# A change to a kernel

A Trainium2 kernel in raw Bass. Each change is traced through the code before it is run; then its result is given, and at the end why.

## The inputs

From the reference program:

~~~python
kernel_name = 'mk_seq_preln_d4_jaxref_r8_07a5ff'
~~~

The reference program's inputs, by name, type and shape:

~~~text
L0_attn_x: float32 [16, 256, 128]
L0_attn_Wqkv: float32 [384, 128]
L0_attn_Wproj: float32 [128, 128]
L0_attn_bproj: float32 [128]
L0_ffn_w_gate: int32 [384, 128]
L0_ffn_w_up: int32 [384, 128]
L0_ffn_w_down: int32 [128, 384]
L1_attn_Wqkv: float32 [128, 384]
L1_attn_bqkv: float32 [384]
L1_attn_Wout: float32 [128, 128]
L1_attn_bout: float32 [128]
L1_ffn_router_w: float32 [16, 128]
L1_ffn_correction_bias: float32 [16]
L1_ffn_gate_w: float32 [16, 128, 32]
L1_ffn_up_w: float32 [16, 128, 32]
L1_ffn_down_w: float32 [16, 32, 128]
L1_ffn_shared_gate_w: float32 [256, 128]
L1_ffn_shared_up_w: float32 [256, 128]
L1_ffn_shared_down_w: float32 [128, 256]
L2_attn_in_proj_w: float32 [128, 128]
L2_attn_conv_w: float32 [128, 1, 4]
L2_attn_conv_b: float32 [128]
L2_attn_W_q: float32 [128, 128]
L2_attn_W_k: float32 [128, 128]
L2_attn_W_v: float32 [128, 128]
L2_attn_W_alpha: float32 [128, 128]
L2_attn_b_alpha: float32 [128]
L2_attn_W_beta: float32 [128, 128]
L2_attn_b_beta: float32 [128]
L2_attn_out_proj_w: float32 [128, 128]
L2_ffn_W1: float32 [512, 128]
L2_ffn_b1: float32 [512]
L2_ffn_W2: float32 [128, 512]
L2_ffn_b2: float32 [128]
L3_attn_Wr: float32 [128, 2]
L3_attn_br: float32 [2]
L3_attn_step_bias: float32 [3]
L3_attn_ln1_g: float32 [128]
L3_attn_ln1_b: float32 [128]
L3_attn_ln2_g: float32 [128]
L3_attn_ln2_b: float32 [128]
L3_attn_ls1: float32 [128]
L3_attn_ls2: float32 [128]
L3_attn_Wqkv: float32 [128, 384]
L3_attn_Wout: float32 [128, 128]
L3_attn_Wgate: float32 [128, 128]
L3_attn_Win_ssm: float32 [128, 256]
L3_attn_conv_w: float32 [128, 1, 4]
L3_attn_conv_b: float32 [128]
L3_attn_Wout_ssm: float32 [128, 128]
L3_attn_Wg: float32 [128, 8]
L3_attn_W1: float32 [8, 128, 256]
L3_attn_W2: float32 [8, 256, 128]
L3_attn_W3: float32 [8, 128, 256]
L3_ffn_router_kernel_DE: float32 [128, 8]
L3_ffn_kernel_gating_EDF: float32 [8, 128, 256]
L3_ffn_kernel_up_EDF: float32 [8, 128, 256]
L3_ffn_kernel_down_EFD: float32 [8, 256, 128]
~~~

## The kernel

This version passes the check below. Parts that the changes do not touch are left out, as marked.

~~~python
from contextlib import ExitStack
import numpy as np
import concourse.bass as bass
from concourse import mybir
F32 = mybir.dt.float32
F32R = mybir.dt.float32r
BF16 = mybir.dt.bfloat16
I32 = mybir.dt.int32
ALU = mybir.AluOpType
ACT = mybir.ActivationFunctionType
AX = mybir.AxisListType
P = 128
BATCH, T, C = 16, 256, 128
TILES = BATCH * T // P
BLK = 512
NBLK = BATCH * T // BLK
H, HD = 16, 8
LN_EPS = 1e-5
BIG = 1e30
ROWS, SORTED = BATCH * T, 2 * TILES + 7
PIECES = 12
# ... lines 22 to 38 left out
class Signal:
    def __init__(self, sem, per, base):
        self.sem, self.per, self.base = sem, per, base
    def at(self, it, k=None):
# ... lines 43 to 54 left out
class Kernel:
# ... lines 56 to 60 left out
        self.ps = ctx.enter_context(nc.psum_tensor("ps", [P, 8, 512], F32))
# ... lines 62 to 66 left out
        self.scr2 = self.sb("scr2", [P, 9728])
# ... lines 68 to 71 left out
        at = 4096
# ... lines 73 to 100 left out
    def signals(self, blocks, **per):
        found = {}
        for name, n in per.items():
            if name not in self.events:
                self.events[name] = [self.sem(name), 1 if name in PRIMED else 0]
            sem, base = self.events[name]
            found[name] = Signal(sem, n, base)
# ... lines 108 to 110 left out
        at, views = 0, {}
# ... lines 112 to 116 left out
    def carve(self, *shapes, base=None):
        out, at = [], 0
        base = self.scr if base is None else base
        for s in shapes:
            n = int(np.prod(s))
            v = base[:, at:at + n]
            if len(s) == 2:
                v = v.rearrange("p (a b) -> p a b", b=s[1])
            elif len(s) == 3:
                v = v.rearrange("p (a b c) -> p a b c", b=s[1], c=s[2])
            elif len(s) == 4:
                v = v.rearrange("p (a b c d) -> p a b c d", b=s[1], c=s[2], d=s[3])
            out.append(v)
            at += n
        assert at <= base.shape[1], (at, base.shape)
        return out
# ... lines 133 to 148 left out
class Norm:
    lag = ()
    def __init__(self, k, tiles, bank, router=None, tail_t=None, scale=None, shift=None, src=None, natural=None):
        self.k, self.J, self.bank, self.router, self.tail_t = k, tiles, bank, router, tail_t
        self.scale, self.shift, self.src, self.natural = scale, shift, src, natural
# ... lines 154 to 171 left out
    def normalise(self, dve, it):
        k = self.k
        dve.wait_ge(self.e["rstd_ready"].sem, self.e["rstd_ready"].at(it))
        if begun(it):
            dve.wait_ge(self.e["turned"].sem, self.e["turned"].at(it - 1))
# ... lines 177 to 190 left out
    def pool_keep(self, pool, it):
        k = self.k
        pool.wait_ge(self.e["xt_ready"].sem, self.e["xt_ready"].at(it))
        k.step(pool)
        pool.tensor_copy(k.XT[:, bass.ts(it, self.J * P)], self.tail_t).then_inc(self.e["kept"].sem, 1)
# ... lines 196 to 199 left out
    def pe(self, pe, it):
        k = self.k
        pe.wait_ge(self.e["xn_ready"].sem, self.e["xn_ready"].at(it))
        if begun(it):
            pe.wait_ge(self.e["xt_ready"].sem, self.e["xt_ready"].at(it - 1))
        for j in range(self.J):
            ins = pe.transpose(k.ps[:, self.bank, j * P:(j + 1) * P], self.out(it, j), k.w["const"]["ident"])
        ins.then_inc(self.e["turned"].sem, 1)
    def pe_route(self, pe, it):
        k = self.k
        pe.wait_ge(self.e["xt_ready"].sem, self.e["xt_ready"].at(it))
# ... lines 211 to 217 left out
    def act(self, act, it):
        k = self.k
        act.wait_ge(self.e["turned"].sem, self.e["turned"].at(it))
        src = k.ps[:, self.bank, 0:self.J * P]
        if self.router is not None:
            if begun(it) and self.natural is None:
                act.wait_ge(self.e["kept"].sem, self.e["kept"].at(it - 1))
# ... lines 225 to 229 left out
        if self.scale is None:
            act.activation(dst, src, ACT.Copy).then_inc(self.e["xt_ready"].sem, 1)
        else:
            act.activation(dst, src, ACT.Identity, bias=self.shift, scale=self.scale).then_inc(self.e["xt_ready"].sem, 1)
# ... lines 234 to 240 left out
class TwiceNorm(Norm):
    lag = (1, 1, 2)
    def __init__(self, k, bank, scale, shift, once):
        super().__init__(k, 4, bank, scale=scale, shift=shift)
        self.once = once
        self.mv2, self.vare2, self.rstd2, self.twice, self.var2 = k.carve((2, 4, 2), (2, 4), (2, 4), (2, 4), (4,),
                                                                          base=k.scr[:, 4000:4100])
# ... lines 248 to 270 left out
    def normalise(self, dve, it):
        k, h = self.k, it % 2
        dve.wait_ge(self.e["rstd_ready"].sem, self.e["rstd_ready"].at(it))
        if it:
            dve.wait_ge(self.e["turned"].sem, self.e["turned"].at(it - 1))
# ... lines 276 to 296 left out
class AheadNorm(Norm):
# ... lines 298 to 310 left out
    def normalise(self, dve, it):
        k, h = self.k, it % 2
        dve.wait_ge(self.e["rstd_ready"].sem, self.e["rstd_ready"].at(it))
        if it:
            dve.wait_ge(self.e["turned"].sem, self.e["turned"].at(it - 1))
# ... lines 316 to 356 left out
    k.add_phase(sp=sp, pool=pool, dve=dve, act=act, pe=pe)
def phase_linear_attention(k):
    nc, ps, w, cst = k.nc, k.ps, k.w["l0"], k.w["const"]
# ... lines 360 to 363 left out
        (512,), (512,), (512,), (512,), (2, 512), (4, 128), (4, 129), (2, 144), (4, 16), (4, 128), (512,), base=k.scr2)
# ... lines 365 to 370 left out
    def there(it):
        return 0 <= it < NBLK
    def wait(eng, name, it):
        if there(it):
            eng.wait_ge(e[name].sem, e[name].at(it))
# ... lines 376 to 387 left out
    def pe(pe):
# ... lines 389 to 408 left out
        def uses(b):
# ... lines 410 to 415 left out
            ins.then_inc(e["out_ready"].sem, 1)
        def turn(c):
            wait(pe, "norm_ready", c)
            if there(c - 2):
                pe.wait_ge(ln.e["xt_ready"].sem, ln.e["xt_ready"].at(c - 2))
            for j in range(4):
                ins = pe.transpose(ps[:, 6, j * P:(j + 1) * P], o[:, j, :], cst["ident"])
            ins.then_inc(e["o_turned"].sem, 1)
        def project(c):
            wait(pe, "oT_kept", c)
            wait(pe, "proj_read", c - 1)
            for j in range(4):
                ins = pe.matmul(ps[:, 7, j * P:(j + 1) * P], oT[:, j * P:(j + 1) * P], w["wproj"], start=True, stop=True)
            ins.then_inc(e["proj_ready"].sem, 1)
# ... lines 430 to 444 left out
    def act(act):
# ... lines 446 to 452 left out
        for it in range(NBLK + 3):
            if there(it):
                feature(it, eq, rq, ps[:, 0, :], "q_ready", "q_read", "phq_ready")
            if there(it - 2):
                wait(act, "o_turned", it - 2)
                wait(act, "proj_ready", it - 3)
                act.activation(oT, ps[:, 6, :], ACT.Copy).then_inc(e["oT_kept"].sem, 1)
            if there(it):
# ... lines 461 to 463 left out
                act.activation(vb[:, :, 0:128].rearrange("p (b t) c -> p b t c", b=2), kpart(128),
                               ACT.Copy).then_inc(e["v_ready"].sem, 1)
            if there(it - 3):
                ln.act(act, it - 3)
    def dve(dve):
        dve.wait_ge(k.arrive["l0"], 16)
        def features(a):
            wait(dve, "q_read", a)
            wait(dve, "out_ready", a - 2)
# ... lines 473 to 477 left out
        def blocks(b):
            wait(dve, "prod_ready", b)
            wait(dve, "out_ready", b - 1)
# ... lines 481 to 485 left out
        def divide(c):
            wait(dve, "out_ready", c)
# ... lines 488 to 553 left out
def phase_ffn(k, w, chunks, per_y, func=ACT.Silu, b1=None, routed=0, comb=None, finish=None, ln=None,
              pre=None, store=None, consts=None, begin=None, beside=None, opening=None):
    nc, ps = k.nc, k.ps
# ... lines 557 to 561 left out
    sil, hT, acc, hu, tmp = k.carve((2, 512), (2, 512), (4, 128), (512,), (4, 128))
    gate, up, down = w
    lag = ln.lag if ln else ()
    wide = k.region[:, 0:8 * BLK].rearrange("p (b c n) -> p b c n", b=2, c=4)
    read, normed, turned, routes = (1, 4, 6, 8) if outs > 1 else (-1, 1, 2, 4)
    def pe(pe):
        if pre:
            pre(pe)
        def gu(it, c):
            if c >= 2:
                pe.wait_ge(e["h_ready"].sem, e["h_ready"].at(it, c - 1))
            else:
                if begun(it):
                    pe.wait_ge(e["h_ready"].sem, e["h_ready"].at(it - 1, chunks - 1 + c))
# ... lines 576 to 586 left out
            ins.then_inc(e["gu_ready"].sem, 1)
            if c < routed:
                pe.wait_ge(e["widened"].sem, e["widened"].at(it, c + 1))
                for j in range(4):
                    ins = pe.matmul(ps[:, 6, j * P:(j + 1) * P], wide[:, it % 2, c, j * P:(j + 1) * P],
                                    k.w["const"]["ident"], start=True, stop=True)
                ins.then_inc(e["spread"].sem, 1)
        def dn(it, c):
            y = c // per_y
            pe.wait_ge(e["h_ready"].sem, e["h_ready"].at(it, c + 1))
# ... lines 597 to 602 left out
            for j in range(4):
                ins = pe.matmul(ps[:, 4 + y % 2, j * P:(j + 1) * P], hT[:, c % 2, j * P:(j + 1) * P],
                                down[:, c * P:(c + 1) * P], start=(c % per_y == 0 and j == 0),
                                stop=(c % per_y == per_y - 1), skip_group_check=True)
            ins.then_inc(e["down_done"].sem, 1)
        def body(it, late):
# ... lines 609 to 611 left out
            for c in range(2, chunks):
                gu(it, c)
                dn(it, c - 1)
                if c == turned:
# ... lines 616 to 636 left out
    def act(act):
        def one(it, c):
            act.wait_ge(e["gu_ready"].sem, e["gu_ready"].at(it, c + 1))
            if gated:
                if c >= 2:
                    act.wait_ge(e["h_ready"].sem, e["h_ready"].at(it, c - 1))
                else:
                    if begun(it):
                        act.wait_ge(e["h_ready"].sem, e["h_ready"].at(it - 1, chunks - 1 + c))
                act.activation(sil[:, c % 2, :], ps[:, 2 * (c % 2), :], func).then_inc(e["act_ready"].sem, 1)
            else:
# ... lines 648 to 652 left out
                act.activation(hT[:, c % 2, :], ps[:, 2 * (c % 2), :], func, bias=b1[:, c:c + 1]).then_inc(e["h_ready"].sem, 1)
        def body(it, late):
            one(it, 0)
            one(it, 1)
            for c in range(2, chunks):
                one(it, c)
                if c == turned:
# ... lines 660 to 675 left out
    def dve(dve):
# ... lines 677 to 687 left out
        def body(it, late):
            if read < 0:
                late(0)
            for c in range(chunks):
                if gated:
                    dve.wait_ge(e["act_ready"].sem, e["act_ready"].at(it, c + 1))
# ... lines 694 to 699 left out
                    if c < routed:
                        dve.tensor_tensor(hu, ps[:, s, :], sil[:, c % 2, :], ALU.mult)
                        dve.drain()
                        dve.wait_ge(e["spread"].sem, e["spread"].at(it, c + 1))
                        dve.tensor_tensor(hT[:, c % 2, :], ps[:, 6, :], hu, ALU.mult).then_inc(e["h_ready"].sem, 1)
                        dve.drain().then_inc(e["spread_read"].sem, 1)
                    else:
                        dve.tensor_tensor(hT[:, c % 2, :], ps[:, s, :], sil[:, c % 2, :],
                                          ALU.mult).then_inc(e["h_ready"].sem, 1)
# ... lines 709 to 782 left out
def phase_route_groups(k):
    w = k.w["l1f"]
    scores_ready = k.sem("scores_ready")
    score, sb, marked, hi, lo, best, least, beside, gs, d1, d2, d3, won, top8, total = k.carve(
# ... lines 787 to 790 left out
    def dve(dve):
        dve.wait_ge(k.arrive["l1f"], 16)
        dve.wait_ge(scores_ready, 1)
        dve.tensor_tensor(sb, score, row4(w["bias"], TILES), ALU.add)
# ... lines 795 to 854 left out
def attention_buffers(k):
    Vp, ob = k.carve((2, 8, 96), (512,), base=k.scr2[:, 6144:8704])
    wqk, wo, rd = k.carve((2, 128), (128,), (4, 8), base=k.scr2[:, 8960:9728])
    nf, bqk, bvc = k.carve((2, 4, 8), (2,), (1,), base=k.small[:, 384:480])
    return (Vp, ob, wqk, wo, rd, nf, bqk, bvc) + tuple(k.carve(
        (2, 4, 256), (2, 4, 256), (2, 4, 256), (2, 256), (2, 2, 4, 32), (2, 2, 128), base=k.scr_r))
class Opening:
    def __init__(self, pe, act, dve, sp):
        self.pe, self.act, self.dve, self.sp = pe, act, dve, sp
class AttentionConstants:
# ... lines 865 to 910 left out
    def dve(self, dve):
        k, w = self.k, self.w
        bvc, sel = attention_buffers(k)[7], attention_buffers(k)[13]
        code, prod = k.carve((8,), (128,), base=k.scr2[:, 9400:9728])
        rows_of = lambda at: k.w["const"]["ident"][:, at:at + 100:33]
# ... lines 916 to 919 left out
        dve.tensor_reduce(code[:, 4:5], k.w["const"]["ident"][:, 16:128:32], AX.X, ALU.add)
# ... lines 921 to 927 left out
        if self.biased:
            dve.wait_ge(k.arrive[self.name], 16)
            dve.tensor_tensor(prod, k.w["const"]["ident"], w["bv"], ALU.mult)
# ... lines 931 to 938 left out
def phase_attention(k, name, w, biased, causal, finish, ln, front, sort=None, spares=None):
    nc, ps, cst = k.nc, k.ps, k.w["const"]
# ... lines 941 to 944 left out
    PT, on, oT, tmp = k.carve((2, 4, 512), (2, 128), (256,), (2, 128), base=k.scr)
# ... lines 946 to 954 left out
    def here(c, half):
# ... lines 956 to 960 left out
    def heads_out(sp, c):
        for half in range(2):
# ... lines 963 to 966 left out
            sig = here(c, half)
# ... lines 968 to 973 left out
    def project(pe, c):
        x = k.XT[:, c * 256:c * 256 + 256]
        for n in range(2):
            ins = pe.matmul(both_heads(c, n), wqk[:, n, :], x, start=True, stop=True)
        ins.then_inc(e["qk_ready"].sem, 1)
    def high(act, c):
        act.wait_ge(e["qk_ready"].sem, e["qk_ready"].at(c))
        if has(c - 2):
            act.wait_ge(here(c, 0).sem, here(c, 0).at(c // 2 - 1))
            act.wait_ge(here(c, 1).sem, here(c, 1).at(c // 2 - 1))
        for n in range(2):
            act.activation(split[:, c % 2, 2 * n, :], both_heads(c, n), ACT.Identity,
                           bias=bqk[:, n:n + 1]).then_inc(e["qk_high"].sem, 1)
    def low(dve, c):
        if has(c - 2):
            dve.wait_ge(here(c, 0).sem, here(c, 0).at(c // 2 - 1))
            dve.wait_ge(here(c, 1).sem, here(c, 1).at(c // 2 - 1))
# ... lines 991 to 1034 left out
    def pe(pe):
        pe.wait_ge(k.arrive["mask"], 16)
        pe.wait_ge(k.arrive["l1f"], 16)
        def turned_scores(b, s, turn):
            g, x, half, par = s // 2, s % 2, s // 4, b % 2
            pair = (2 * x, 2 * x + 1)
            if turn == 0:
# ... lines 1042 to 1047 left out
            if turn in (1, 2):
                kt = turn - 1
# ... lines 1050 to 1053 left out
            if turn == 3:
# ... lines 1055 to 1061 left out
            if turn == 4 and causal:
# ... lines 1063 to 1067 left out
        def scores(c, p, turn):
            g, x, par = p // 2, p % 2, c % 2
            if turn == 0:
                if p % 4 == 0:
                    sig = here(c, p // 4)
# ... lines 1073 to 1077 left out
            if turn in (1, 2):
                qt = turn - 1
# ... lines 1080 to 1083 left out
                if turn == 2 and not causal:
                    ins.then_inc(e["nat_ready"].sem, 1)
            if turn == 4 and causal:
# ... lines 1087 to 1105 left out
        def turn_values(c):
# ... lines 1107 to 1111 left out
            for n in range(4):
                ins = pe.transpose(ps[:, 7, n * P:(n + 1) * P], ob[:, n * P:(n + 1) * P], cst["ident"])
            ins.then_inc(e["o_turned"].sem, 1)
        def turn_heads(c):
            pe.wait_ge(e["heads_ready"].sem, e["heads_ready"].at(c))
            for t in range(2):
                ins = pe.transpose(ps[:, 7, t * P:(t + 1) * P], on[:, t, :], cst["ident"])
            ins.then_inc(e["heads_turned"].sem, 1)
        def project_next(c):
# ... lines 1121 to 1126 left out
            if has(c - 4):
                pe.wait_ge(ln.e["xt_ready"].sem, ln.e["xt_ready"].at(c - 4))
            project(pe, c)
        def turn_maxima(c, half):
            pe.wait_ge(e["comb_ready"].sem, e["comb_ready"].at(c, half + 1))
            if half:
                if has(c + 2):
                    pe.wait_ge(e["qk_split"].sem, e["qk_split"].at(c + 2))
                if has(c - 2):
                    pe.wait_ge(ln.e["xt_ready"].sem, ln.e["xt_ready"].at(c - 2))
# ... lines 1137 to 1146 left out
            for qt in range(2):
                ins = pe.transpose(ps[:, 7, qt * P:qt * P + P],
                                   comb[:, half, qt].rearrange("p a c -> p (a c)").bitcast(F32), cst["ident"])
# ... lines 1150 to 1160 left out
        def route(c):
            pe.wait_ge(ln.e["xt_ready"].sem, ln.e["xt_ready"].at(c))
# ... lines 1163 to 1169 left out
        for b, s in steps:
            c, p = nat_of(b, s)
            for turn in range(5):
                if has(b):
                    turned_scores(b, s, turn)
                if has(c):
                    scores(c, p, turn)
# ... lines 1177 to 1211 left out
    def act(act):
# ... lines 1213 to 1221 left out
        def keep_maxima(c, half):
# ... lines 1223 to 1229 left out
            act.activation(mt[:, half, :], ps[:, 7, 0:256], ACT.Copy).then_inc(e["mt_kept"].sem, 1)
        def keep_values(c):
# ... lines 1232 to 1234 left out
            for m in range(2):
                ins = act.activation(vh[:, c % 2, :, m, :].rearrange("p a (n c) -> p a n c", c=16)[:, :, 0:3:2, 0:HD],
                                     ps[:, 7, 256:512].rearrange("p (a n m d) -> p m a n d", n=2, m=2, d=HD)[:, m], ACT.Copy)
            ins.then_inc(e["v_kept"].sem, 1)
        def keep_sums(c):
# ... lines 1240 to 1242 left out
            act.activation(ob, ps[:, 6, :], ACT.Copy).then_inc(e["o_kept"].sem, 1)
        def keep_heads(c):
# ... lines 1245 to 1247 left out
            if biased:
                ins = act.activation(oT, ps[:, 7, 0:256], ACT.Identity, bias=bvc)
            else:
                ins = act.activation(oT, ps[:, 7, 0:256], ACT.Copy)
            ins.then_inc(e["heads_kept"].sem, 1)
        def keep_logits(c):
            act.wait_ge(ln.e["logits_ready"].sem, ln.e["logits_ready"].at(c))
            n = ln.router.shape[1]
            act.activation(k.logits[:, 2 * c:2 * c + 2, 0:n], ps[:, 7, 256:256 + 2 * n].rearrange("p (j n) -> p j n", n=n),
                           ACT.Copy).then_inc(ln.e["logits_read"].sem, 1)
# ... lines 1258 to 1277 left out
    def dve(dve):
# ... lines 1279 to 1291 left out
        def normalised(c):
# ... lines 1293 to 1295 left out
            turned = ps[:, 7, :].rearrange("p (n a u d) -> p n a u d", a=8, u=2, d=HD)
            dve.reciprocal(rd, turned[:, :, :, 1, 0])
            dve.drain()
            for m in range(2):
                ins = dve.tensor_tensor(on.rearrange("p t (a m d) -> p m t a d", m=2, d=HD)[:, m],
                                        turned[:, 2 * m:2 * m + 2, :, 0, :],
# ... lines 1302 to 1329 left out
    front(Opening(project, high, low, heads_out))
# ... lines 1331 to 1339 left out
def phase_delta_inputs(k, qkv, alpha, beta, la, gam):
    nc, ps, cst, w = k.nc, k.ps, k.w["const"], k.w["l2a"]
# ... lines 1342 to 1344 left out
    c, sg, xc, gt, sq, n2, rn, mean, bias = k.carve(
# ... lines 1346 to 1351 left out
    def there(it):
        return 0 <= it < NBLK
    def wait(eng, name, it, n=None):
        if there(it):
            eng.wait_ge(e[name].sem, e[name].at(it, n))
    def heads(ap):
        return ap.rearrange("p t (b d) -> p t b d", d=64)
    def pe(pe):
        pe.wait_ge(k.arrive["l2a"], 16)
        for n, rows in enumerate((w["ba"], w["bb"])):
            ins = pe.transpose(ps[:, 7, n * P:(n + 1) * P], rows, cst["ident"])
        ins.then_inc(bias_turned, 1)
        pe.wait_ge(means_set, 1)
        def project(it):
            wait(pe, "conv_ready", it - 1)
            pe.matmul(ps[:, 0, :], w["win"], k.XT[:, cols(it)], start=True, stop=True).then_inc(e["xp_ready"].sem, 1)
# ... lines 1368 to 1390 left out
        for it in range(-1, NBLK + 1):
            if there(it + 1):
                project(it + 1)
# ... lines 1394 to 1403 left out
        pe.matmul(ps[:, 0, 0:64], cst["upinc"], flat, start=True, stop=True)
        pe.matmul(ps[:, 0, 64:128], cst["gt"], flat, start=True, stop=True).then_inc(last["log_sums"].sem, 1)
    def act(act):
# ... lines 1407 to 1410 left out
        def gate(it, n):
            wait(act, "gate_turned", it, n + 1)
            wait(act, "means_ready", it - 1)
            act.activation(gt[:, n, :], ps[:, 4 + n, :], ACT.Sigmoid,
                           bias=bias[:, n:n + 1]).then_inc(e["gate_kept"].sem, 1)
        act.wait_ge(means_set, 1)
        for it in range(-1, NBLK):
            if there(it):
# ... lines 1419 to 1422 left out
                act.activation(qkv[:, tl(it), 0:256], ps[:, 1:3, :].rearrange("p a (j c) -> p (a j) c", c=256),
                               ACT.Copy).then_inc(e["qk_kept"].sem, 1)
            if there(it + 1):
                conv_gate(it + 1)
            if there(it):
                gate(it, 1)
                wait(act, "v_ready", it)
                act.activation(qkv[:, tl(it), 256:384], tiles4(ps[:, 3, :]), ACT.Copy).then_inc(e["v_read"].sem, 1)
# ... lines 1431 to 1439 left out
    def dve(dve):
        halves = cst["bd64"].rearrange("p (h d) -> p h d", d=64)[:, :, 0]
# ... lines 1442 to 1444 left out
        dve.tensor_copy(bias, ps[:, 7, 0:2 * P].rearrange("p (n c) -> p n c", c=P)[:, :, 0])
# ... lines 1446 to 1463 left out
        def scale(it):
# ... lines 1465 to 1469 left out
        for it in range(-1, NBLK):
# ... lines 1471 to 1476 left out
            if there(it - 1):
                scale(it - 1)
        scale(NBLK - 1)
# ... lines 1480 to 1484 left out
def phase_delta_rule(k, qkv, beta, la, gam):
    nc, ps, cst, w = k.nc, k.ps, k.w["const"], k.w["l2a"]
    LV = 6
    e = k.signals(NBLK, sums_ready=1, dim_ready=1, ratio_sum=2, ratio_exp=2, ratio_ready=2, qk_turned=4,
# ... lines 1489 to 1491 left out
                  u1_ready=1, u1_kept=1, o_ready=1, oT_kept=1, out_ready=1, out_read=1)
    ln = Norm(k, 4, 7)
    slu, ratio, fade, kqo = k.carve((8, 128), (8, 128), (8, 128), (2, 2, 384))
    tri, Y0, XY, T1, XTm, levels, first, eye, U, S, R, oT, wkt, dim = k.carve(
        (2, 8, 256), (8, 64), (2, 2, 4, 64), (8, 64), (8, 128), (5, 64), (64,), (64,), (4, 128), (2, 128), (2, 128),
        (512,), (2, 128), (2, 128), base=k.scr2)
# ... lines 1498 to 1516 left out
    def turned(a, t):
        return kqe[:, t // 2, :] if t % 2 == 0 else kqo[:, a % 2, t // 2, :]
    def there(it):
        return 0 <= it < NBLK
    def wait(eng, name, it, n=None):
        if there(it):
            eng.wait_ge(e[name].sem, e[name].at(it, n))
    def pool(pool):
# ... lines 1525 to 1527 left out
        def window(it):
# ... lines 1529 to 1538 left out
            if there(a):
                wait(pool, "ratio_sum", a - 1)
                logs = la[:, tl(a), :].rearrange("p t h -> p (t h)")
                pool.tensor_tensor(slu, row4(cst["upinc"], 8), spread_last(logs, P), ALU.mult).then_inc(e["sums_ready"].sem, 1)
                pool.drain()
                rates = beta[:, tl(a), :].rearrange("p t h -> p (t h)")
                pool.tensor_tensor(fade, row4(cst["upinc"], 8), spread_last(rates, P), ALU.mult)
# ... lines 1546 to 1555 left out
    def pe(pe):
        pe.transpose(ps[:, 7, 0:P], cst["lvl"][:, 0:P], cst["ident"]).then_inc(masks[1], 1)
        pe.wait_ge(masks[0], 1)
        def ratio_sums(a, c):
            wait(pe, "sums_ready", a)
            wait(pe, "tri_kept", a - 1)
            pe.matmul(ps[:, 4 + c, :], cst["gt"], slu[:, units(c)].rearrange("p u c -> p (u c)"), start=True,
                      stop=True).then_inc(e["ratio_sum"].sem, 1)
        def turn_qk(a, t):
# ... lines 1565 to 1572 left out
            for n, src in enumerate(srcs):
                ins = pe.transpose(ps[:, 4 + t % 2, n * P:(n + 1) * P], src, cst["ident"])
            ins.then_inc(e["qk_turned"].sem, 1)
        def squares(a, c):
            wait(pe, "qk_kept", a)
            wait(pe, "tri_kept", a, 2 * c)
            for t in range(2 * c, 2 * c + 2):
                for h in range(2):
                    ins = pe.matmul(ps[:, 4 + h, 256 * (t % 2):256 * (t % 2) + 256], turned(a, t)[hs(h), 0:128],
                                    turned(a, t)[hs(h), 0:256], start=True, stop=True)
# ... lines 1583 to 1654 left out
        def first_values(v):
            wait(pe, "corner_kept", v)
            wait(pe, "out_read", v - 1)
# ... lines 1658 to 1662 left out
        def state(v):
            wait(pe, "u0_kept", v)
            wait(pe, "wkt_ready", v)
            if there(v - 2):
                pe.wait_ge(ln.e["xt_ready"].sem, ln.e["xt_ready"].at(v - 2))
# ... lines 1668 to 1670 left out
        def carry(v):
            wait(pe, "s_kept", v)
            for b in range(2):
                pe.matmul(ps[:, 7, (2 + b) * P:(3 + b) * P], turned(v, 2 * b + 1)[:, 0:128], S[:, b, :], start=True,
                          stop=True)
            for b in range(2):
                ins = pe.matmul(ps[:, 6, (2 * b + 1) * P:(2 * b + 2) * P], S[:, b, :], turned(v, 2 * b + 1)[:, 256:384],
# ... lines 1678 to 1693 left out
        def project(v):
            wait(pe, "oT_kept", v)
            for t in range(4):
                ins = pe.matmul(ps[:, 6, t * P:(t + 1) * P], oT[:, t * P:(t + 1) * P], w["wout"], start=True, stop=True)
            ins.then_inc(e["out_ready"].sem, 1)
        def gap(it, n):
            a, v, z = it + 1, it - 1, it - 2
            if there(v):
# ... lines 1702 to 1711 left out
                if n == 9:
                    project(v)
# ... lines 1714 to 1745 left out
    def act(act):
        def four(bank, n, rows):
            return ps[rows, bank, 256 * n:256 * n + 256].rearrange("p (n c) -> p n c", c=64)
        def keep_xy(it, l, hf):
            wait(act, "xy_ready", it, 2 * l + hf + 1)
            if l < LV - 1:
                ins = act.activation(XY[:, hf].rearrange("p s n c -> p (s n c)"), ps[:, 2 * hf + 1, :], ACT.Copy)
            else:
# ... lines 1754 to 1757 left out
                act.activation(XY[parts[0], hf, 0], four(2 * hf + 1, 0, parts[0]), ACT.Copy)
                for a in range(2):
                    ins = act.activation(XTm[parts[a], units(hf), 64 * a:64 * a + 64], four(2 * hf + 1, 1, parts[a]), ACT.Copy)
            ins.then_inc(e["xy_kept"].sem, 1)
        def keep_corner(it, hf):
            wait(act, "corner_ready", it, hf + 1)
            act.activation(XTm[parts[0], units(hf), 64:128], four(2 * hf, 0, parts[0]),
                           ACT.Copy).then_inc(e["corner_kept"].sem, 1)
# ... lines 1766 to 1770 left out
        def keep_qk(a, t):
# ... lines 1772 to 1777 left out
            act.activation(turned(a, t), ps[:, 4 + t % 2, 0:n], ACT.Copy).then_inc(e["qk_kept"].sem, 1)
        def keep_values(v, c):
# ... lines 1780 to 1783 left out
            act.activation(chunk(U, c), tiles4(ps[:, 6 + c, 0:256]), ACT.Copy).then_inc(e[name + "kept"].sem, 1)
        def keep_outputs(v):
            wait(act, "o_ready", v)
            wait(act, "out_ready", v - 1)
            act.activation(oT, ps[:, 6, :], ACT.Copy).then_inc(e["oT_kept"].sem, 1)
# ... lines 1789 to 1823 left out
    def dve(dve):
        lvl = cst["lvl"].rearrange("p (l c) -> p l c", c=P)
        for a in range(2):
            c = slice(64 * a, 64 * a + 64)
            dve.tensor_copy(levels[parts[a]], lvl[parts[a], 1:6, c])
            dve.tensor_copy(eye[parts[a], :], cst["ident"][parts[a], c])
# ... lines 1830 to 1875 left out
        def keep_state(v):
            wait(dve, "s_ready", v)
            wait(dve, "carry_ready", v - 1)
            dve.tensor_tensor(S, tiles4(ps[:, 7, 0:256]), row4(cst["bd64"], 2), ALU.mult).then_inc(e["s_kept"].sem, 1)
# ... lines 1880 to 1885 left out
        def subtract_rows(v):
            wait(dve, "out_ready", v)
            xb = k.X[:, tl(v), :]
            dve.tensor_tensor(xb, xb, tiles4(ps[:, 6, :]), ALU.subtract)
            dve.drain().then_inc(e["out_read"].sem, 1)
# ... lines 1891 to 1923 left out
def phase_mix_inputs(k, xp, ssm, gate, wsum, opening):
    nc, ps, w, cst = k.nc, k.ps, k.w["l3a"], k.w["const"]
    e = k.signals(NBLK, xz_ready=1, nat_in=1, z_gate=1, g_gate=1, r_biased=1, r_kept=1, conv_ready=1, conv_gate=1, ssm_in=1,
                  ssm_out=1, ssm_read=1)
    c, sg, zg, u, share, wr, br, hl = k.carve((2, 512), (512,), (2, 512), (2, 512), (32, 5), (5,), (5,), (3, 32))
# ... lines 1929 to 1934 left out
    def there(it):
        return 0 <= it < NBLK
    def wait(eng, name, it):
        if there(it):
            eng.wait_ge(e[name].sem, e[name].at(it))
    def pe(pe):
        pe.wait_ge(router_set, 1)
        def project(it):
            wait(pe, "conv_ready", it - 1)
            pe.matmul(ps[:, 0, :], w["win"][:, 0:P], k.XT[:, cols(it)], start=True, stop=True)
            wait(pe, "z_gate", it - 1)
            pe.matmul(ps[:, 1, :], w["win"][:, P:2 * P], k.XT[:, cols(it)], start=True,
                      stop=True).then_inc(e["xz_ready"].sem, 1)
# ... lines 1948 to 1961 left out
        for it in range(-2, NBLK):
            if there(it + 2):
                project(it + 2)
# ... lines 1965 to 1972 left out
    def act(act):
# ... lines 1974 to 1985 left out
        def share_of(it):
            wait(act, "g_gate", it)
            wait(act, "r_kept", it)
            for t in range(4 * it, 4 * it + 4):
                act.activation(gate[:, t, :], gate[:, t, :], ACT.Copy, scale=share[:, t, 0:1])
        def keep(it):
            wait(act, "ssm_out", it)
            for j in range(4):
                t = 4 * it + j
                ins = act.activation(ssm[:, t, :], ps[:, 4, j * P:(j + 1) * P], ACT.Identity, scale=share[:, t, 4:5])
# ... lines 1996 to 2065 left out
class Dispatch:
    def __init__(self, k, rows, weights, soft, factor=None):
# ... lines 2068 to 2071 left out
        self.kept = k.XT[:, 0:TILES * (P + 1)].rearrange("p (t c) -> p t c", c=P + 1)
        self.names = self.kept.bitcast(I32)[:, :, P:P + 1].rearrange("p t a -> p (t a)")
# ... lines 2074 to 2077 left out
        name, self.number, self.tile_no, self.first_row, self.base, at8, self.sel, self.both, self.prod, self.found, self.t = (
            k.carve((2, 32), (2, 32), (32,), (8,), (8,), (4, 8), (4, 2, 8), (5, 8), (4, 2, 8), (4, 2), (4,), base=self.room))
        self.no, self.at8 = name.bitcast(I32), at8.bitcast(mybir.dt.uint32)
        self.down, self.gap, self.r = k.carve((TILES, 8), (TILES,), (TILES,), base=self.room)
# ... lines 2082 to 2084 left out
    def prepare(self, dve):
# ... lines 2086 to 2096 left out
        dve.tensor_copy(self.base, self.first_row)
# ... lines 2098 to 2118 left out
    def exps(self, act):
        o = self.once
        act.wait_ge(o["shifted"].sem, o["shifted"].at(0))
        act.activation(self.down, self.down, ACT.Exp).then_inc(o["prob_exp"].sem, 1)
# ... lines 2123 to 2127 left out
    def shift(self, dve):
        dve.tensor_tensor(self.down, self.top8, self.top8[:, :, 0:1].broadcast_to([P, TILES, 8]),
                          ALU.subtract).then_inc(self.once["shifted"].sem, 1)
    def weigh(self, dve):
        o, gap, r, second = self.once, self.gap, self.r, self.down[:, :, 1]
        dve.wait_ge(o["prob_exp"].sem, o["prob_exp"].at(0))
        dve.tensor_reduce(r, self.down, AX.X, ALU.add)
# ... lines 2135 to 2141 left out
    def share(self, dve):
        o, w, gap, r, second = self.once, self.weights, self.gap, self.r, self.down[:, :, 1]
# ... lines 2144 to 2159 left out
    def rank(self, pe, b, out):
# ... lines 2161 to 2169 left out
        pe.matmul(out.rearrange("p (t n) -> p t n", n=8), k.w["const"]["ident"], row4(self.base, 5), start=False, stop=True,
                  skip_group_check=True).then_inc(e["ranked"].sem, 1)
    def places(self, dve, b, out):
# ... lines 2173 to 2177 left out
        dve.tensor_copy(self.base, up[:, 4])
# ... lines 2179 to 2197 left out
    def send(self, pool, b, n, tiles=range(4)):
        for t in tiles:
            t += 4 * b
            pool.indirect_dma_start(self.rows, bass.IndirectOffsetOnAxis(ap=self.place[:, n, t:t + 1], axis=0),
                                    self.kept[:, t, :], None).then_inc(self.sent[2 * n + b % 2].sem, 16)
# ... lines 2203 to 2205 left out
    def tables(self, dve, room):
        n_rows, over, tiles, low, upto, tile, done, of, before, whole = self.k.carve(
            (8,), (8, 32), (8,), (8, 8), (8,), (72,), (72, 8), (72,), (72,), (2, 72), base=room)
        dve.tensor_tensor(n_rows, self.base, self.first_row, ALU.subtract)
        dve.tensor_tensor(low, spread_last(self.tile_no[:, 0:8], 8), row4(self.tile_no[:, 0:8], 8), ALU.is_ge)
        for n in range(3):
            dve.tensor_scalar(tile[:, 32 * n:min(32 * n + 32, 72)], self.tile_no[:, 0:min(32, 72 - 32 * n)], 32.0 * n, None,
                              ALU.add)
        dve.drain()
        dve.tensor_scalar(self.tile_no, self.tile_no, float(P), None, ALU.mult)
        dve.drain()
        dve.tensor_tensor(over, spread_last(n_rows, 32), row4(self.tile_no, 8), ALU.is_gt)
        dve.drain()
        dve.tensor_reduce(tiles, over, AX.X, ALU.add)
        dve.drain()
        dve.tensor_tensor(low, low, row4(tiles, 8), ALU.mult)
        dve.drain()
        dve.tensor_reduce(upto, low, AX.X, ALU.add)
        dve.drain()
        dve.tensor_tensor(done, row4(upto, 72), spread_last(tile, 8), ALU.is_le)
        dve.drain()
        dve.tensor_reduce(of, done, AX.X, ALU.add)
        dve.drain()
        dve.tensor_tensor(done, done, row4(tiles, 72), ALU.mult)
        dve.drain()
        dve.tensor_reduce(before, done, AX.X, ALU.add)
        dve.drain()
        dve.tensor_tensor(before, tile, before, ALU.subtract)
        dve.tensor_scalar(whole[:, 0, :], of, 7.0, 256.0, ALU.min, ALU.mult)
        dve.tensor_scalar(of, of, float(ROWS), None, ALU.mult)
        dve.drain()
        dve.scalar_tensor_tensor(whole[:, 1, :], before, float(P), of, ALU.mult, ALU.add)
        dve.drain()
        dve.tensor_copy(self.table, whole)
        dve.drain()
def phase_sorted_experts(k, d, w, results, arrive, affine=None, scale=None, beside=None, load=None, pieces=1):
# ... lines 2242 to 2251 stand in the diff
    def wait(eng, name, j):
        if there(j):
            eng.wait_ge(e[name].sem, e[name].at(j))
    def landed(eng, j):
        if there(j):
            eng.wait_ge(stores[j % 4].sem, stores[j % 4].at(j // 4))
# ... lines 2258 to 2267 stand in the diff
            arrived(sp, j - 4)
            sp.dma_start(xin[:, j % IN, :], d.rows[bass.ds(row, P), :]).then_inc(loads[j % 4].sem, 16)
    def pe(pe):
        pe.wait_ge(arrive, 16 * pieces)
# ... lines 2272 to 2348 stand in the diff
    def pool(pool):
        for j in range(SORTED):
            wait(pool, "out_read", j)
            landed(pool, j - 4)
            pool.indirect_dma_start(results, bass.IndirectOffsetOnAxis(ap=names[:, j % IN, P:P + 1], axis=0),
                                    y[:, j % OUT, :], None).then_inc(stores[j % 4].sem, 16)
        for j in range(SORTED - OUT, SORTED):
            landed(pool, j)
    k.add_phase(sp=sp, pe=pe, act=act, dve=dve, pool=pool)
class Gathered:
    def __init__(self, k, results, weights, into, places=2):
        self.k, self.weights, self.into, self.places = k, weights, into, places
        self.there = results[0:2 * TILES * P, :].rearrange("(n p t) c -> n p t c", n=2, p=P)
        self.e = k.signals(NBLK, rows_done=1)
        self.back = [k.signals(NBLK // places, **{"load_%d" % n: 32})["load_%d" % n] for n in range(places)]
        self.y, = k.carve((places, 8, P))
    def sp(self, sp, b):
        if b >= self.places:
            sp.wait_ge(self.e["rows_done"].sem, self.e["rows_done"].at(b - self.places))
        for n in range(2):
            sp.dma_start(self.y[:, b % self.places, 4 * n:4 * n + 4, :], self.there[n, :, 4 * b:4 * b + 4, :]).then_inc(
                self.back[b % self.places].sem, 16)
    def dve(self, dve, b):
        dve.wait_ge(self.back[b % self.places].sem, self.back[b % self.places].at(b // self.places))
        for n in range(2):
            for j in range(4):
                t = 4 * b + j
                ins = dve.scalar_tensor_tensor(self.into[:, t, :], self.y[:, b % self.places, 4 * n + j, :],
                                               self.weights[:, n, t:t + 1], self.into[:, t, :], ALU.mult, ALU.add)
            if n == 0:
                dve.drain()
        ins.then_inc(self.e["rows_done"].sem, 1)
        dve.drain()
def phase_between(k, g, d, ln):
# ... lines 2383 to 2403 left out
    def pe(pe):
        pe.wait_ge(k.arrive["l3f"], 16 * PIECES)
# ... lines 2406 to 2428 left out
    k.add_phase(sp=sp, dve=dve, pe=pe, act=act, pool=pool)
def phase_last_rows(k, g, out):
# ... lines 2431 to 2443 left out
    def act(act):
        for b in range(NBLK):
            arrived(act, b)
            for j in range(4):
                y = g.y[:, b % g.places, 4 + j, :]
                ins = act.activation(y, y, ACT.Copy, scale=g.weights[:, 1, 4 * b + j:4 * b + j + 1])
# ... lines 2450 to 2464 left out
    k.add_phase(sp=sp, act=act, dve=dve, pool=pool)
def eight_layers(nc, dram):
    with ExitStack() as ctx:
# ... lines 2468 to 2472 left out
        def add_y(bias=None):
            def finish(dve, it, acc, tmp, e):
                y = tiles4(k.ps[:, 4, :])
                xb = X[:, bass.ts(it, 4), :]
                if bias is None:
                    dve.tensor_tensor(xb, xb, y, ALU.add)
                else:
                    dve.tensor_tensor(tmp, y, row4(bias), ALU.add)
# ... lines 2481 to 2485 left out
        def add_attention(dve, it, y, tmp, e):
            dve.tensor_tensor(tmp, y, row4(k.w["l1a"]["bout"], 2), ALU.add).then_inc(e["proj_read"].sem, 1)
            dve.drain()
            xb = X[:, bass.ts(it, 2), :]
            dve.tensor_tensor(xb, xb, tmp, ALU.add)
            dve.drain()
        tail_t = k.scr2[:, 8704:8960]
# ... lines 2493 to 2526 left out
        phase_ffn(k, (w["gate"], w["up"], w["down"]), 6, 6, routed=4, finish=add_y(), ln=Norm(k, 4, 7),
# ... lines 2528 to 2546 left out
        def blend(dve, it, y, tmp, e):
            tl = bass.ts(it, 2)
# ... lines 2549 to 2558 left out
        phase_attention(k, "l3a", w, False, False, blend,
                        Norm(k, 2, 7, router=w["wg"], tail_t=tail_t, scale=w["g2"], shift=w["be2"],
                             src=lambda t: xp[:, t, :], natural=d.kept),
                        lambda opening: phase_mix_inputs(k, xp, ssm, gate, k.small[:, 320:352], opening), sort=d,
                        spares=spares)
        def late_load(sp, n):
            width = k.wload["l3f"].shape[1]
            part = slice(n * width // PIECES, (n + 1) * width // PIECES)
# ... lines 2567 to 2569 left out
        phase_sorted_experts(k, d, (both_of("l3m"), m["down"]), results, k.arrive["l3m"], affine=(w["g2"], w["be2"]),
                             scale=ls2, beside=halted, load=late_load)
        g = Gathered(k, results, d.weights, X)
        d = Dispatch(k, rows_f, two_weights(k.combine.rearrange("p t c -> p (t c)")[:, P:P + 64]), True)
        phase_between(k, g, d, Norm(k, 4, 7, router=f["router"], tail_t=k.scr2[:, 8192:8704], natural=d.kept))
        phase_sorted_experts(k, d, (both_of("l3f"), f["down"]), results, k.arrive["l3f"], pieces=PIECES)
# ... lines 2576 to 2605 left out
def constants():
    f = np.float32
    i, j = np.arange(P)[:, None], np.arange(P)[None, :]
    c = {"ident": i == j, "low": i >= j, "upinc": i <= j, "gt": i > j}
# ... lines 2610 to 2623 left out
def layout(x):
# ... lines 2625 to 2634 left out
    w["l1f"] = dict(router=g("L1_ffn_router_w").T, bias=rows(g("L1_ffn_correction_bias")),
                    gate=np.concatenate([flat(g("L1_ffn_gate_w")), g("L1_ffn_shared_gate_w").T], 1),
                    up=np.concatenate([flat(g("L1_ffn_up_w")), g("L1_ffn_shared_up_w").T], 1),
                    down=np.concatenate([chunked(g("L1_ffn_down_w").reshape(512, P)),
# ... lines 2639 to 2655 left out
    w["l3m"] = dict(gate=flat(g(n + "W1")), up=flat(g(n + "W3")), down=chunked(g(n + "W2").reshape(2048, P)))
    w["l3f"] = dict(router=g("L3_ffn_router_kernel_DE"), gate=flat(g("L3_ffn_kernel_gating_EDF")),
                    up=flat(g("L3_ffn_kernel_up_EDF")), down=chunked(g("L3_ffn_kernel_down_EFD").reshape(2048, P)))
# ... lines 2659 to 2678 left out
~~~

## The check

Each version is built for the chip and then run in the instruction-level simulator with its race detector on. The run must end, and the outputs must be finite and agree with the reference within bounds. A version can fail by a data race, a semaphore race, a deadlock, NaN or inf, wrong values, a read of memory that it has not written, or a refusal by the build. The simulator fills memory that was never written with NaN and refuses most reads of bytes that still belong to an earlier tile.

## Change 1, to the kernel above

~~~diff
--- before.py
+++ after.py
@@ -2242,10 +2242,11 @@
     ps, cst = k.ps, k.w["const"]
     gate_up_of, down = w
     e = k.signals(SORTED, turned=1, xt_ready=1, kept=1, gu_ready=1, act_ready=1, h_ready=1, out_ready=1, out_read=1)
-    IN, OUT = 8, 4
+    IN, OUT, DEEP = 16, 4, 4
     loads = [k.signals((SORTED - n + 3) // 4, **{"load_%d" % n: 16})["load_%d" % n] for n in range(4)]
     stores = [k.signals((SORTED - n + 3) // 4, **{"scatter_%d" % n: 16})["scatter_%d" % n] for n in range(4)]
-    xin, xT, sil, hT, y, here = k.carve((IN, P + 1), (2, P), (2, 2 * P), (2, 2 * P), (OUT, P), (2, 2, 2 * P))
+    xin, xT, sil, hT = k.carve((IN, P + 1), (DEEP, P), (DEEP, 2 * P), (DEEP, 2 * P))
+    here, y = k.carve((DEEP, 2, 2 * P), (OUT, P), base=k.scr2[:, 6144:8704])
     names = xin.bitcast(I32)
     def there(j):
         return 0 <= j < SORTED
@@ -2258,10 +2259,16 @@
     def arrived(eng, j):
         if there(j):
             eng.wait_ge(loads[j % 4].sem, loads[j % 4].at(j // 4))
+    def turned_at(j):
+        return ps[:, j % 2, 0:P]
+    def hidden_at(j):
+        return ps[:, 2 + j % DEEP, :]
+    def out_at(j):
+        return ps[:, 6 + j % 2, 0:P]
     def sp(sp):
         for j in range(SORTED):
-            if load and j >= 2 * IN and j % 4 == 0 and j < 2 * IN + 4 * PIECES:
-                load(sp, (j - 2 * IN) // 4)
+            if load and j >= 16 and j % 4 == 0 and j < 16 + 4 * PIECES:
+                load(sp, (j - 16) // 4)
             row = sp.value_load(d.table[0:1, 1, j:j + 1], min_val=0, max_val=8 * ROWS + 6 * P)
             wait(sp, "turned", j - IN)
             landed(sp, j - IN)
@@ -2272,77 +2279,77 @@
         def turn(j):
             arrived(pe, j)
             wait(pe, "xt_ready", j - 2)
-            pe.transpose(ps[:, j % 2, 0:P], xin[:, j % IN, 0:P], cst["ident"]).then_inc(e["turned"].sem, 1)
+            pe.transpose(turned_at(j), xin[:, j % IN, 0:P], cst["ident"]).then_inc(e["turned"].sem, 1)
         def gate_up(j):
             wait(pe, "xt_ready", j)
             wait(pe, "kept", j)
-            wait(pe, "h_ready", j - 2)
+            wait(pe, "h_ready", j - DEEP)
             for n in range(2):
                 for c in range(2):
-                    ins = pe.matmul(ps[:, 2 + j % 2, 256 * n + P * c:256 * n + P * c + P],
-                                    here[:, j % 2, n, P * c:P * c + P], xT[:, j % 2, :], start=True, stop=True)
+                    ins = pe.matmul(hidden_at(j)[:, 256 * n + P * c:256 * n + P * c + P],
+                                    here[:, j % DEEP, n, P * c:P * c + P], xT[:, j % DEEP, :], start=True, stop=True)
             ins.then_inc(e["gu_ready"].sem, 1)
         def project(j):
             at = pe.value_load(d.table[0:1, 0, j:j + 1], min_val=0, max_val=7 * 256)
             wait(pe, "h_ready", j)
             wait(pe, "out_read", j - 2)
             for c in range(2):
-                ins = pe.matmul(ps[:, 4 + j % 2, 0:P], hT[:, j % 2, P * c:P * c + P], down[:, bass.ds(at + P * c, P)],
+                ins = pe.matmul(out_at(j), hT[:, j % DEEP, P * c:P * c + P], down[:, bass.ds(at + P * c, P)],
                                 start=(c == 0), stop=(c == 1))
             ins.then_inc(e["out_ready"].sem, 1)
-        for j in range(-2, SORTED + 1):
+        for j in range(-4, SORTED + 2):
             if there(j):
                 gate_up(j)
-            if there(j + 2):
-                turn(j + 2)
-            if there(j - 1):
-                project(j - 1)
+            if there(j + 4):
+                turn(j + 4)
+            if there(j - 2):
+                project(j - 2)
     def act(act):
         act.wait_ge(arrive, 16 * pieces)
         def keep_weights(j):
             at = act.value_load(d.table[0:1, 0, j:j + 1], min_val=0, max_val=7 * 256)
-            wait(act, "gu_ready", j - 2)
-            act.activation(here[:, j % 2], gate_up_of[:, :, bass.ds(at, 256)], ACT.Copy).then_inc(e["kept"].sem, 1)
+            wait(act, "gu_ready", j - DEEP)
+            act.activation(here[:, j % DEEP], gate_up_of[:, :, bass.ds(at, 256)], ACT.Copy).then_inc(e["kept"].sem, 1)
         def keep_turned(j):
             wait(act, "turned", j)
-            wait(act, "gu_ready", j - 2)
+            wait(act, "gu_ready", j - DEEP)
             if affine:
-                ins = act.activation(xT[:, j % 2, :], ps[:, j % 2, 0:P], ACT.Identity, scale=affine[0], bias=affine[1])
+                ins = act.activation(xT[:, j % DEEP, :], turned_at(j), ACT.Identity, scale=affine[0], bias=affine[1])
             else:
-                ins = act.activation(xT[:, j % 2, :], ps[:, j % 2, 0:P], ACT.Copy)
+                ins = act.activation(xT[:, j % DEEP, :], turned_at(j), ACT.Copy)
             ins.then_inc(e["xt_ready"].sem, 1)
-        for j in range(-2, SORTED):
+        for j in range(-3, SORTED):
             if j == 2:
                 d.exps(act)
             if j == 5:
                 d.gap_exps(act)
             if there(j):
                 wait(act, "gu_ready", j)
-                wait(act, "h_ready", j - 2)
-                act.activation(sil[:, j % 2, :], ps[:, 2 + j % 2, 0:256], ACT.Silu).then_inc(e["act_ready"].sem, 1)
-            if there(j + 2):
-                keep_turned(j + 2)
-                keep_weights(j + 2)
+                wait(act, "out_ready", j - DEEP)
+                act.activation(sil[:, j % DEEP, :], hidden_at(j)[:, 0:256], ACT.Silu).then_inc(e["act_ready"].sem, 1)
+            if there(j + 3):
+                keep_turned(j + 3)
+                keep_weights(j + 3)
     def dve(dve):
         d.shift(dve)
-        for j in range(SORTED + 1):
+        for j in range(SORTED + 3):
             if j == 4:
                 d.weigh(dve)
             if j == 8:
                 d.share(dve)
             if there(j):
                 wait(dve, "act_ready", j)
-                wait(dve, "out_ready", j - 2)
-                dve.tensor_tensor(hT[:, j % 2, :], ps[:, 2 + j % 2, 256:512], sil[:, j % 2, :],
+                wait(dve, "out_ready", j - DEEP)
+                dve.tensor_tensor(hT[:, j % DEEP, :], hidden_at(j)[:, 256:512], sil[:, j % DEEP, :],
                                   ALU.mult).then_inc(e["h_ready"].sem, 1)
-            if there(j - 1):
-                wait(dve, "out_ready", j - 1)
-                landed(dve, j - 1 - OUT)
-                out = ps[:, 4 + (j - 1) % 2, 0:P]
+            if there(j - 3):
+                wait(dve, "out_ready", j - 3)
+                landed(dve, j - 3 - OUT)
+                out = out_at(j - 3)
                 if scale is None:
-                    ins = dve.tensor_copy(y[:, (j - 1) % OUT, :], out)
+                    ins = dve.tensor_copy(y[:, (j - 3) % OUT, :], out)
                 else:
-                    ins = dve.tensor_tensor(y[:, (j - 1) % OUT, :], out, scale, ALU.mult)
+                    ins = dve.tensor_tensor(y[:, (j - 3) % OUT, :], out, scale, ALU.mult)
                 ins.then_inc(e["out_read"].sem, 1)
             if beside and j < TILES:
                 beside(dve, j)
~~~

### Trace

**Step 1. The diff, in order.**
- Constants: `IN` 8 to 16, new `DEEP` = 4, `OUT` stays 4.
- Carving: `xin`, `xT`, `sil`, `hT` in `k.scr`; `here` and `y` move to `k.scr2[:, 6144:8704]`.
- PSUM: `turned_at` banks 0-1, `hidden_at` banks 2-5 (was 2-3), `out_at` banks 6-7 (was 4-5).
- SP: the `load` condition is written with the literal 16.
- PE: `gate_up` waits `h_ready` at j-4; loop -4..72 issues `gate_up(j)`, `turn(j+4)`, `project(j-2)`.
- ACT: `kept`/`xt_ready` reuse waits `gu_ready` at j-4; `sil` waits `out_ready` at j-4; loop from -3 with lookahead 3.
- DVE: `hT` waits `out_ready` at j-4; the output copy lags by 3; range SORTED+3.

**Step 2. Space.** `k.scr` now holds 16*129 + 4*128 + 4*256 + 4*256 = 2064+512+1024+1024 = 4624 words. Attention carves 4096+256+256+256 = 4864 from the whole `k.scr` through the same assertion, so 4624 fits. In `k.scr2`, `here` takes 4*2*256 = 2048 (6144..8191) and `y` takes 512 (8192..8703): 2560, exactly the slice width. The three-dimension branch of `carve` gives `here[:, s]` shape [P,2,256], matching `gate_up_of[:, :, ds(at,256)]`.

**Step 3. Who else owns those bytes?** Attention places `Vp` and `ob` (1536+512) at 6144..8191, so anything live through attention, such as the sorting state and `xp`, should not be there. `tail_t=k.scr2[:, 8192:8704]` belongs to `phase_between`. Could `Dispatch.room` be in 8192..8703? Its assignment is left out. However, the second `Dispatch` is active in `phase_between` beside that `tail_t`, which argues against it. `k.scr` below 4864 is taken by attention while `sort=d` is active, so the room is not there either. `halted` and `k.wload` placement are left out.

**Step 4. Input ring.** Sixteen slots but four load semaphores: can loads j and j+4 mix counts? SP runs `arrived(sp, j - 4)` before each load, so one load per semaphore is in flight. A DMA's sixteen increments arrive separately, as the Trainium skill's DMA page states, and this wait requires the full count first. Slot j%16 is rewritten after `wait(sp, "turned", j - IN)` and `landed(sp, j - IN)`. For j=16 that is transpose 0 and scatter 0, which are the readers of columns 0..127 and of the name column. Load 70 waits for 54. The scatters likewise have `landed(pool, j - 4)`.

**Step 5. PE and ACT, first trips.** PE j=-4..-1 issues `turn(0)`..`turn(3)`; `turn(2)` waits `xt_ready` 0, which ACT gives at j=-3, needing only `turned` 0 and `arrive`. `turn(3)` waits `xt_ready` 1, from ACT j=-2. PE j=0: `gate_up(0)` waits xt/kept 0. `turn(4)` waits `xt_ready` 2, from ACT j=-1. ACT j=0 waits `gu_ready` 0, already issued, then does silu(0) and keeps 3. PE j=1 needs xt 1; `turn(5)` needs xt 3, given at ACT j=0. The start advances.

**Step 6. Middle trip, j=20.** `gate_up(20)` needs xt/kept 20 (ACT 17) and h 16 (DVE 16). `turn(24)` needs xt 22 (ACT 19), which needs gu 19. `project(18)` needs h 18 (DVE 18) and `out_read` 16, issued by DVE trip 19. That trip first needs `act_ready` 19, hence gu 19 and `out_ready` 15, all from earlier PE trips. Its `landed` is for 12, freed by Pool after `out_read` 12. Nothing points forward.

**Step 7. Side work on ACT and DVE.** ACT runs `d.exps` at 2; DVE called `shift` before its loop. `d.weigh` at DVE 4 waits `prob_exp`, given at ACT 2. DVE 3 needs `out_ready` 0, which PE gives at trip 2. `gap_exps` at ACT 5 has hidden lines; as a consumer of `weigh` it follows `weigh` at DVE 4, and that `weigh` needs silu only up to 3. `share` at 8 lies behind ACT 5. No cycle appears.

**Step 8. Last trips.** SORTED = 71. PE ends at j=72 with `project(70)`. ACT ends at 70. DVE ends at 73 with output 70, whose `landed` is 66. Pool drains 67..70. Every producer index is covered and guarded by `there`.

**Step 9. Slot reuse at depth 4.** `xT` and `here` slot j%4: ACT waits `gu_ready` j-4, raised by the last matmul, and matmuls finish in program order per the Trainium skill's TensorE page. `sil`: ACT waits `out_ready` j-4; that projection waited for h j-4, whose multiply read `sil`. `hT`: the same `out_ready` directly. `y`: DVE output i waits `landed` i-4, and the scatter was its reader.

**Step 10. PSUM.** Transposes alternate banks 0/1 behind `xt_ready` j-2. In hidden bank 2+j%4, ACT reads after `gu_ready`, DVE after `act_ready`, and PE returns after `h_ready` j-4. Output bank 6+j%2 is rewritten after `out_read` j-2. Banks 0-1, 2-5 and 6-7 are disjoint, and in the hidden banks, which both ACT and DVE read, these waits keep the two from meeting in one bank. Whether `beside` touches banks 5-7 is unseen.

**Step 11. Late loading.** The trigger index is still 16, but what it implies is weaker. Before, SP at j=16+4n had passed `turned` and `landed` of 7+4n, so DVE had completed `beside` through tile 7+4n. Now it has passed only 4n-1: output 4n-1 is made in DVE trip 4n+2, before that trip's `beside`, so `beside` is known only through 4n+1. Would a piece overwrite what `halted` reads? Each piece is (8+2048+2048+2048)/12, about 513 columns, roughly four tiles, so an overlaid `xp`-like buffer would be exposed. The destination and any wait are in lines 2567-2569 and in the allocator, both left out. This stays open, not established.

**Step 12. Weighing.** The printed pipeline shows a closed dependency for every slot, bank and semaphore, and a deadlock-free order. The riskiest new access is the reload of `xin` at depth 16, closed by `arrived(sp, j - 4)` with `landed(sp, j - IN)`. Residual risk is the weaker pacing of `late_load` and hidden owners of 8192..8703. The forecast is a pass.

Verdict before the run: it passes the check (chance of passing: 73 in 100).

### Result

The version passed the check.

## Why change 1 passed

A near version failed with a data race:

~~~text
PsumBankConflict: PSUM bank conflict (core 0): PE WRITE(ps) and the earlier Activation READ(ps) both use PSUM bank 0, partitions 0-31, and nothing orders them: the earlier instruction is Activation instruction #1116 and engine PE is only synchronized with Activation instructions through #1115.
Prior Instruction I-23331 : ACT Activation wait:S[turned]>=81 out=[dt.float32@scr_set+2064:[[4992, 128], [1, 128]]] in=[dt.float32@ps_set:[[4096, 128], [1, 128]], dt.float32@w_l3a_set+10:[[2200, 128], [1, 1]], dt.float32@w_l3a_set+9:[[2200, 128], [1, 1]], 0] func=ActivationFunctionType.Identity  update:S[xt_ready]++1
[cut]
~~~

From that version to this one:

~~~diff
--- before.py
+++ after.py
@@ -2261,9 +2261,9 @@
             eng.wait_ge(loads[j % 4].sem, loads[j % 4].at(j // 4))
     def turned_at(j):
-        return ps[:, j % 2, 256 * (j // 2 % 2):256 * (j // 2 % 2) + P]
+        return ps[:, j % 2, 0:P]
     def hidden_at(j):
         return ps[:, 2 + j % DEEP, :]
     def out_at(j):
-        return ps[:, 6 + j % 2, 256 * (j // 2 % 2):256 * (j // 2 % 2) + P]
+        return ps[:, 6 + j % 2, 0:P]
     def sp(sp):
         for j in range(SORTED):
@@ -2279,5 +2279,5 @@
         def turn(j):
             arrived(pe, j)
-            wait(pe, "xt_ready", j - DEEP)
+            wait(pe, "xt_ready", j - 2)
             pe.transpose(turned_at(j), xin[:, j % IN, 0:P], cst["ident"]).then_inc(e["turned"].sem, 1)
         def gate_up(j):
@@ -2293,5 +2293,5 @@
             at = pe.value_load(d.table[0:1, 0, j:j + 1], min_val=0, max_val=7 * 256)
             wait(pe, "h_ready", j)
-            wait(pe, "out_read", j - 4)
+            wait(pe, "out_read", j - 2)
             for c in range(2):
                 ins = pe.matmul(out_at(j), hT[:, j % DEEP, P * c:P * c + P], down[:, bass.ds(at + P * c, P)],
~~~

The tightest place is the transpose bank. `turned_at(j)` alternates between PSUM banks 0 and 1, while `turn` now runs four tiles ahead. What keeps it right is `wait(pe, "xt_ready", j - 2)`: PE may not write bank j % 2 until ACT has finished reading tile j-2 from it. `out_at` has the same shape, held by `wait(pe, "out_read", j - 2)`.

The near version put tiles j and j+2 in different halves of one bank (`256 * (j // 2 % 2)`) and waited only for `j - DEEP`. The halves share no bytes, but they share the bank. Its run reports a PE write against the ACT `xt_ready` activation's read of bank 0, partitions 0-31, with PE synchronised only through #1115 and not #1116. The ACT output at `scr_set+2064` is `xT` slot 0, so the pair is likely tiles 0 and 2, where `j - DEEP` is negative and no wait is issued.

The message supplies the bank rule; the Trainium skill's PSUM page agrees, guarding by bank and quadrant, not by address. The near version's `out_read` wait at `j - 4` is the same mistake towards DVE, but the printed message does not show it.

The trace in hindsight. The forecast was right. Step 10 decided it, with `xt_ready` j-2 and `out_read` j-2 guarding the alternating banks; steps 5 and 6 show that these waits do not deadlock. The recounts hold: 4624 and 4864 words, 2560 words, SORTED 71, last project 70.

Step 11 is false for n=0: "beside is known only through 4n+1". There 4n-1 is -1, `there` skips both waits, and SP's trips 0 to 15 establish no `beside` at all. From n=1 the figure holds. Step 12 rightly finds the `xin` reload closed, but the fault shown by the near version lies elsewhere, at the transpose bank of step 10.

Steps 3, 7, 10 and 11 lean on left-out lines: `room`, `gap_exps`, `halted`, and the `late_load` destination. The run reports no fault from any of them in the simulator; on the chip, not run.

To carry over. When a software pipeline is deepened, check each PSUM slot's reuse wait by bank, not by bytes: two tiles in different halves of one bank still need the earlier reader finished before PE writes.
